# A change to a kernel

A Trainium2 kernel in raw Bass. Each change is traced through the code before it is run; then its result is given, and at the end why.

## The inputs

The reference program's inputs, by name, type and shape:

~~~text
x: float32 [5120, 64]
adj: float32 [5120, 5120]
L0_gnn_W_u: float32 [64, 64]
L0_gnn_diag_u: float32 [2048]
L0_gnn_par_u: float32 [2]
L0_gnn_W_i: float32 [64, 64]
L0_gnn_diag_i: float32 [3072]
L0_gnn_par_i: float32 [2]
L0_gnn_ln_gamma: float32 [64]
L0_gnn_ln_beta: float32 [64]
L1_gnn_W: float32 [64, 64]
L1_gnn_Theta: float32 [64, 64]
L1_gnn_Wq: float32 [64, 64]
L1_gnn_bq: float32 [64]
L1_gnn_Wv: float32 [64, 64]
L1_gnn_bv: float32 [64]
~~~

## The kernel

This version passes the check below. Parts that the changes do not touch are left out, as marked.

~~~python
import concourse.bass as bass
from concourse import mybir
FP32 = mybir.dt.float32
FP32R = mybir.dt.float32r
INT32 = mybir.dt.int32
ALU = mybir.AluOpType
ACT = mybir.ActivationFunctionType
AX = mybir.AxisListType
P = 128
N = 5120
D = 64
NB = N // P
NU = 2048
UB = NU // P
BANK = 512
NQ = N // BANK
PER = BANK // P
CH = 2 * BANK
# ... lines 19 to 23 left out
TGS = NB // 2
T_BUFS = 5
HALF = 4 * N // 2
# ... lines 27 to 30 left out
LOWEST = -3.0e38
def at_least(eng, sem, value):
    if not (isinstance(value, int) and value <= 0):
        eng.wait_ge(sem, value)
def wait_alone(eng, sem, value, other):
    if not isinstance(value, int):
        value = eng.to_reg(value)
        eng.wait_ge(other, 1)
    at_least(eng, sem, value)
class Chain:
    def __init__(self, eng, sem):
        self.eng, self.sem, self.base, self.n = eng, sem, 0, 0
# ... lines 43 to 63 left out
def columns(tensor, first, size):
    return tensor[:, first:first + size] if isinstance(first, int) else tensor[:, bass.ds(first, size)]
# ... lines 66 to 76 left out
    def at(self, name, offset, shape, dt=FP32):
        return self.nc.alloc_sbuf_tensor_at(name, shape, dt, offset=offset)
# ... lines 79 to 87 left out
class Kernel:
    def __init__(self, nc, ins, out):
# ... lines 90 to 94 left out
        self.hp_v = nc.dram_tensor("pruned", (N, N), FP32).ap().rearrange("(b p) n -> b p n", p=P)
        m = Memory(nc)
        region = [m.take(4 * N) for _ in range(9)]
        self.ring = [m.at(f"ring{r}", region[r], [P, N]) for r in range(RING_A)]
        self.work = [m.at(f"work{r}", region[4 + r], [P, N]) for r in range(2)]
        self.stat_op = m.at("stat_op", region[6], [P, N], FP32R)
        self.mov_hi = m.at("mov_hi", region[7], [P, N], FP32R)
        self.mov_lo = m.at("mov_lo", region[8], [P, N], FP32R)
        self.colsum = m.at("colsum", region[6], [P, 3 * BANK])
# ... lines 104 to 111 stand in the diff
        self.emb = m.at("emb", region[6] + HALF, [P, NB, D])
        self.xin = m.at("xin", region[7], [P, NB, D])
        self.xc = m.at("xc", region[7] + HALF, [P, NB, D])
# ... lines 115 to 121 stand in the diff
        self.w_ui = [m.at(f"w_{c}", o + 8 * BANK + 4 * P + j * 4 * D, [D, D]) for j, c in enumerate("ui")]
        self.beta = m.at("beta", o + 8 * BANK + 4 * P + 8 * D, [P, D])
        o = region[8]
        self.w_vw = m.at("w_vw", o, [P, 2, 2 * D])
        self.vw = m.at("vw", o + 1024, [P, 2, 2 * D])
        self.h2_t = m.at("h2_t", o + 2560, [P, 2 * P])
        self.n_t = m.at("n_t", o + 3584, [P, P])
# ... lines 129 to 133 left out
        self.n_t4 = [m.at(f"n_t4{r}", region[4] + r * 4 * BANK, [D, BANK]) for r in range(2)]
        self.msg = m.at("msg", region[8], [P, NB, D])
# ... lines 136 to 140 left out
        self.n1 = m.new("n1", [P, NB, D])
        self.ident = m.new("ident", [P, P])
        self.sel = m.new("sel", [P, P])
        self.stat_blk = [m.new(f"stat_blk{r}", [P, P], FP32R) for r in range(2)]
        self.e_blk = [m.new(f"e_blk{r}", [P, D]) for r in range(2)]
        self.w_q8 = m.new("w_q8", [P, 2, 2 * D])
        self.b_q2 = m.new("b_q2", [P, 1])
        self.b_q8 = m.new("b_q8", [P, 1])
        self.ones = m.new("ones", [P, 1])
# ... lines 150 to 152 left out
        self.rows = m.new("rows", [P, NB])
# ... lines 154 to 165 left out
        self.pair = [m.new(f"pair{j}", [P, 2, 1]) for j in range(3)]
# ... lines 167 to 174 left out
        self.ps = nc.alloc_psum_tensor("ps", [P, 8 * BANK], FP32)
        self.constants = self.sem("constants")
    def sem(self, name):
        assert name not in self.sems, name
        self.sems[name] = self.spare.pop(0) if self.spare else self.nc.alloc_semaphore(name)
        return self.sems[name]
    def fresh_semaphores(self):
        used = {sem.num: sem for name, sem in self.sems.items() if name != "constants"}
        with self.nc.Block() as block:
            @block.gpsimd
            def _(pool):
                first = min(used)
                for n in range(min(used), max(used) + 1):
                    if n + 1 not in used:
                        pool.sem_clear(range(first, n + 1))
                        first = n + 2
            for engine in (block.sync, block.scalar, block.vector, block.tensor):
                @engine
                def _(eng):
                    eng.wait_ge(self.constants, 1)
        self.sems = {"constants": self.constants}
# ... lines 196 to 198 left out
    def bank(self, b, cols=BANK, first=0, rows=slice(0, P)):
        return self.ps[rows, b * BANK + first:b * BANK + first + cols]
    def half_acc(self, q, cols=BANK, first=0):
        return self.bank(q // 2, cols, first, slice(D * (q % 2), D * (q % 2) + D))
# ... lines 203 to 217 left out
def column_pass(k, tag, src, operand, ring, down=False, resident=False, degrees=False,
# ... lines 219 to 223 left out
    with nc.Block() as block:
        @block.sync
        def _(sp):
            if "sync" in first:
                first["sync"](sp)
            load_ring(k, sp, src, loaded, used, ring, down, resident)
        @block.gpsimd
        def _(pool):
            if "gpsimd" in first:
                first["gpsimd"](pool)
        @block.scalar
        def _(act):
            if "scalar" in first:
                first["scalar"](act)
            def place(s, r, turn):
                if "scalar" in between and isinstance(s, int) and s < ring:
                    between["scalar"](act, s)
                if not (isinstance(s, int) and s < 2):
                    act.wait_ge(used, s - 1)
                nc.scalar.activation(k.e_blk[r % 2][:], block_of(operand, NB - 1 - s if down else s),
                                     ACT.Copy).then_inc(placed, 1)
            steps(act, place, ring, NB)
        @block.vector
        def _(dve):
            if "vector" in first:
                first["vector"](dve)
        @block.tensor
        def _(pe):
            if "tensor" in first:
                first["tensor"](pe)
            def product(s, r, turn):
# ... lines 255 to 260 left out
                for q in range(NQ):
                    done = nc.tensor.matmul(k.half_acc(q), k.e_blk[r % 2][:], rows[:, q * BANK:(q + 1) * BANK],
                                            start=begin, stop=True, skip_group_check=True)
                if degrees:
                    for q in range(NQ):
                        done = nc.tensor.matmul(k.bank(5 + q // 4, rows=slice(32 * (q % 4), 32 * (q % 4) + 1)),
# ... lines 267 to 270 left out
def by_blocks(k, tag, wide, tall, scale=None):
# ... lines 272 to 274 left out
    with nc.Block() as block:
        @block.scalar
        def _(act):
            for b in range(NQ // 2):
                nc.scalar.activation(wide[:, b * BANK:(b + 1) * BANK], k.bank(b), ACT.Copy).then_inc(out, 1)
        @block.tensor
        def _(pe):
            for b in range(NQ // 2):
                pe.wait_ge(out, b + 1)
                at_least(pe, read, b - 1)
                for m in range(PER):
                    c = b * BANK + m * P
                    done = nc.tensor.transpose(k.bank(6 + b % 2, P, m * P), wide[:, c:c + P], k.ident[:])
                done.then_inc(turned, 1)
        @block.vector
        def _(dve):
            for b in range(NQ // 2):
                dve.wait_ge(turned, b + 1)
                for h in range(2):
                    src = k.bank(6 + b % 2).rearrange("p (m h d) -> p m h d", h=2, d=D)[:, :, h, :]
                    if scale is None:
                        done = nc.vector.tensor_copy(tall_v[:, b, h], src)
                    else:
                        s = scale[:].rearrange("p (q h m) -> p q h m", h=2, m=PER)[:, b, h]
                        done = nc.vector.tensor_tensor(tall_v[:, b, h], src,
# ... lines 300 to 302 left out
def embed_and_columns(k):
# ... lines 304 to 312 left out
    HT_BANKS, HW_BANK, DIAG_BANK = (5, 6), 7, 0
# ... lines 314 to 355 left out
    def vector(dve):
        link = Chain(dve, own)
        def norm(part):
# ... lines 359 to 368 left out
            nc.vector.tensor_scalar(rows, rows, 1.0 / D, LN_EPS, ALU.mult, ALU.add).then_inc(ln_var, 1)
# ... lines 370 to 374 left out
        def embed(part):
# ... lines 376 to 379 left out
            nc.vector.tensor_tensor(k.emb[:, b, :], k.emb[:, b, :], k.h[:, b, :], ALU.add).then_inc(e_ready, 1)
# ... lines 381 to 395 left out
    def weights_products(pe, part):
        pe.wait_ge(h_ready, part + 1)
        at_least(pe, ht_copied, 2 * part)
        for j in range(2):
            for m in range(PER):
                done = nc.tensor.transpose(k.bank(HT_BANKS[j], P, m * P, slice(0, D)),
                                           k.h[:, part * BP + j * PER + m, :], k.ident[:])
            done.then_inc(ht_done, 1)
        pe.wait_ge(ht_copied, 2 * part + 2)
        at_least(pe, e_ready, part)
        for n in range(BP):
            done = nc.tensor.matmul(k.bank(HW_BANK, D, n * D), k.h_t[n // PER][:, n % PER * P:(n % PER + 1) * P],
                                    k.w_ui[0 if part * BP + n < UB else 1][:], start=True, stop=True)
        done.then_inc(hw_done, 1)
    def tensor(pe):
        pe.wait_ge(pool_own, 3)
        pe.wait_ge(s_par, N_PAR * 16)
        nc.tensor.transpose(k.bank(DIAG_BANK, NB), k.diag_rows[:], k.ident[0:NB, 0:NB]).then_inc(diag_t, 1)
# ... lines 414 to 421 left out
def network_and_features(k):
    nc, i = k.nc, k.i
    s_par, zeroed = k.sem("feature_weights"), k.sem("feature_zeros")
    loaded, used = k.sem_list("pair_loaded", RING_A), k.sem("pair_used")
    t_ready, t_copied = k.sem("transposed"), k.sem("transposed_copied")
    h2_done, h2_copied = k.sem("h2_done"), k.sem("h2_copied")
    back, back_read = k.sem("h2_back"), k.sem("h2_back_read")
# ... lines 429 to 445 stand in the diff
    with nc.Block() as block:
        @block.sync
        def _(sp):
            sp.wait_ge(zeroed, 3)
            for dst, src in ((k.gamma[:], i["ln_gamma"].partition_broadcast(P)),
# ... lines 451 to 453 left out
                             (k.w_q8[0:D, 0, 0:D], i["Wq"]), (k.w_q8[0:D, 0, D:2 * D], i["Wq"]),
                             (k.w_q8[D:P, 1, 0:D], i["Wq"]), (k.w_q8[D:P, 1, D:2 * D], i["Wq"]),
# ... lines 456 to 461 left out
        def _(pool):
            nc.gpsimd.memset(k.w_vw[:], 0.0).then_inc(zeroed, 1)
            nc.gpsimd.memset(k.b_vw[:], 0.0).then_inc(zeroed, 1)
            nc.gpsimd.memset(k.w_q8[:], 0.0).then_inc(zeroed, 1)
            def save(t, r, turn):
                pool.wait_ge(n_ready, t + 1)
                nc.gpsimd.tensor_copy(pair_of(k.n1, t), k.ln_out[:]).then_inc(n_saved, 1)
            steps(pool, save, 1, PAIRS)
        @block.scalar
        def _(act):
            def step(p, r, turn):
                now = not (isinstance(p, int) and p == PAIRS)
                before = not (isinstance(p, int) and p == 0)
                def copy_group(g):
                    act.wait_ge(t_ready, TGS * p + g + 1)
                    nc.scalar.activation(k.adj_t[g % T_BUFS][:], k.bank(bank_of[g]), ACT.Copy).then_inc(t_copied, 1)
                for g in range(TGS):
                    if before and g == 1:
                        act.wait_ge(h2_done, p)
                        at_least(act, back, p - 1)
                        nc.scalar.activation(k.h2_t[:], k.bank(H2_BANK, 2 * P), ACT.Copy).then_inc(h2_copied, 1)
                    if now:
                        copy_group(g)
                    if before and g in ROOTS_AT:
                        act.wait_ge(var, 2 * (p - 1) + ROOTS_AT.index(g) + 1)
                        nc.scalar.activation(k.pair[1][:], k.pair[0][:], ACT.Sqrt).then_inc(root, 1)
                    if before and g == N_AT:
                        act.wait_ge(nt_done, p)
                        nc.scalar.activation(k.n_t[:], k.bank(NT_BANK, P), ACT.Copy).then_inc(nt_copied, 1)
                    if before and g == V_AT + 2:
                        act.wait_ge(v_ready, p)
                        for j in range(2):
                            b = NB - 2 - 2 * (p - 1) + j
                            nc.scalar.activation(k.xw_sq[:, 0:D], k.vw[:, j, D:2 * D], ACT.Square,
                                                 accum_out=columns(k.ssq_xw, b, 1)).then_inc(xw_own, 1)
                            act.wait_ge(xw_own, 4 * (p - 1) + 2 * j + 1)
# ... lines 498 to 503 stand in the diff
            link = Chain(dve, own)
            two = [P, 2, D]
# ... lines 506 to 511 stand in the diff
                    link(nc.vector.bn_stats(k.bn[j][:], k.ln_in[:, j, :]), k.constants)
                for j in range(2):
                    link(nc.vector.bn_aggr(k.mv[:, j, :], k.bn[j][:]), k.constants)
                nc.vector.tensor_scalar(k.pair[0][:], k.mv[:, :, 1:2], LN_EPS, None, ALU.add).then_inc(var, 1)
                dve.wait_ge(root, 2 * t + which + 1)
                inv_sqrt(nc, link, k.pair[1][:], k.pair[0][:], k.pair[1][:], k.pair[2][:])
                link(nc.vector.tensor_tensor(k.ln_out[:], k.ln_in[:], k.mv[:, :, 0:1].to_broadcast(two), ALU.subtract))
                link(nc.vector.tensor_tensor(k.ln_out[:], k.ln_out[:], k.pair[1][:].to_broadcast(two), ALU.mult))
            def step(t, r, turn):
                link.restart(2 + OPS * t)
                dve.wait_ge(back, t + 1)
                nc.vector.tensor_copy(k.ln_in[:], k.bank(BACK_BANK, P)).then_inc(back_read, 1)
                dve.wait_ge(back_read, t + 1)
                at_least(dve, n_saved, t)
                at_least(dve, nt_done, t)
                at_least(dve, xw_own, 4 * t)
                norm(t, 0)
                link(nc.vector.tensor_tensor(k.ln_out[:], k.ln_out[:], k.gamma[:].unsqueeze(1).to_broadcast(two), ALU.mult), k.constants)
                link(nc.vector.tensor_tensor(k.ln_in[:], k.ln_out[:], pair_of(k.x1, t), ALU.add), k.constants)
                norm(t, 1)
                nc.vector.tensor_scalar(k.ln_out[:], k.ln_out[:], 0.0, None, ALU.max).then_inc(n_ready, 1)
                wait_alone(dve, n_ready, t + 1, k.constants)
                link(nc.vector.tensor_copy(pair_of(k.x1, t), k.ln_in[:]))
                dve.wait_ge(v_done, t + 1)
                at_least(dve, used, 2 * t)
# ... lines 537 to 542 stand in the diff
        def _(pe):
            def slots(r):
                b = (NB - 2 - 2 * r) % RING_A
                return k.ring[b], k.ring[b + 1]
            def step(p, r, turn):
                now = not (isinstance(p, int) and p == PAIRS)
                before = not (isinstance(p, int) and p == 0)
                blocks, old = slots(r), slots((r - 1) % PAIR_SLOTS)
                def bank_free(event):
                    e = last_in_bank(event, before)
                    if e == "back":
                        pe.wait_ge(back_read, p)
                    elif e == "n":
# ... lines 556 to 563 stand in the diff
                    if g == 0 and c == 0:
                        for j in (1, 0):
                            wait_loaded(pe, loaded, 2 * r + 1 - j, turn, True)
                    for j in range(2):
                        col = (2 * g + c) * P
                        done = nc.tensor.transpose(k.bank(bank_of[g], P, (2 * c + j) * P),
                                                   blocks[j][:, col:col + P], k.ident[:])
                    if c == 1:
                        done.then_inc(t_ready, 1)
                def product(q, g):
                    pe.wait_ge(t_copied, TGS * q + g + 1)
                    if g == 0:
                        at_least(pe, h2_copied, q)
                    for c in range(2):
                        done = nc.tensor.matmul(k.bank(H2_BANK, 2 * P, 0, slice(D * c, D * c + D)), k.col[:, 2 * g + c, :],
                                                k.adj_t[g % T_BUFS][:, 2 * P * c:2 * P * (c + 1)],
                                                start=g == 0, stop=g == TGS - 1)
                    if g == TGS - 1:
                        done.then_inc(h2_done, 1)
                def features(n):
# ... lines 584 to 586 left out
                    for q in range(2 * n % NQ, 2 * n % NQ + 2):
                        done = nc.tensor.matmul(k.half_acc(q), k.vw[:, j, 0:D], old[j][:, q * BANK:(q + 1) * BANK],
                                                start=isinstance(p, int) and p == 1 and n < NQ // 2, stop=True,
                                                skip_group_check=True)
                    if n % (NQ // 2) == NQ // 2 - 1:
                        done.then_inc(used, 1)
                unit = 0
                for g in range(TGS):
# ... lines 595 to 605 left out
                    if before and g == BACK_AT:
                        pe.wait_ge(h2_copied, p)
                        bank_free("back")
                        for j in range(2):
                            done = nc.tensor.matmul(k.bank(BACK_BANK, D, j * D), k.h2_t[:, j * P:(j + 1) * P],
                                                    k.sel[:, 0:D], start=True, stop=True)
                        done.then_inc(back, 1)
                    if before and g == N_AT:
                        pe.wait_ge(n_ready, p)
                        bank_free("n")
                        nc.tensor.transpose(k.bank(NT_BANK, P), k.ln_out[:].rearrange("p j d -> p (j d)"),
                                            k.ident[:]).then_inc(nt_done, 1)
                    if before and g == V_AT:
                        pe.wait_ge(nt_copied, p)
# ... lines 620 to 702 stand in the diff
                nc.vector.tensor_copy(k.conn[:], k.rows[:]).then_inc(var, 1)
                dve.wait_ge(var, which)
                dve.wait_ge(root, which)
                inv_sqrt(nc, link, k.rows2[:], k.rows[:], k.rows2[:], k.rows3[:])
# ... lines 707 to 716 left out
def score_products(k, pe, out, stationary, ch):
    for part, begin in ((k.mov_hi, True), (k.mov_lo, False)):
        for h in range(2):
            c = ch * CH + h * BANK
            done = k.nc.tensor.matmul(out[:, h * BANK:(h + 1) * BANK], stationary[:], part[:, c:c + BANK],
                                      start=begin, stop=not begin)
    return done
SUM_BANKS = ((0, 4), (16, 3), (28, 3))
def softmax_pass(k, tag, attention, first_slot, loaded, ready, following=None, first_sync=None):
# ... lines 726 to 732 left out
    LAG = 2
    def rows_of(r):
        return k.ring[(first_slot + r) % RING_A]
    with nc.Block() as block:
        @block.sync
        def _(sp):
            if first_sync is not None:
                first_sync(sp)
            def load(s, r, turn):
                if isinstance(s, int) and s < RING_A:
                    return
                wait_alone(sp, used, s - RING_A + 1, k.constants)
# ... lines 745 to 752 left out
        def _(pool):
            def step(s, r, turn):
                if not (isinstance(s, int) and s < 2):
                    pool.wait_ge(scored, NCH * (s - 1))
                c = s * P
                if attention:
                    nc.gpsimd.tensor_copy(k.stat_blk[r % 2][:], columns(k.stat_op, c, P)).then_inc(stat_ready, 2)
                else:
                    for half, part in ((slice(0, D), k.mov_hi), (slice(D, P), k.mov_lo)):
                        src = part[half, c:c + P] if isinstance(c, int) else part[half, bass.ds(c, P)]
                        nc.gpsimd.tensor_copy(k.stat_blk[r % 2][half, :], src).then_inc(stat_ready, 1)
            steps(pool, step, RING_A, NB)
        @block.tensor
        def _(pe):
            def step(s, r, turn):
                now = not (isinstance(s, int) and s >= NB)
                before = attention and not (isinstance(s, int) and s < LAG)
                if now:
                    pe.wait_ge(stat_ready, 2 * s + 2)
                for ch in range(NCH):
# ... lines 773 to 775 left out
                    if before and ch % 2 == 0:
# ... lines 777 to 781 left out
                        for h in range(4):
                            c = (first_block + h * per) * P
                            done = nc.tensor.matmul(k.bank(4 + ch // 2, per * P, rows=slice(32 * h, 32 * h + 1)),
                                                    k.rz_blk[(r - LAG) % 2][:], rows_of(r - LAG)[:, c:c + per * P],
                                                    start=isinstance(s, int) and s == LAG, stop=True, skip_group_check=True)
                if before:
                    done.then_inc(summed, 1)
            steps(pe, step, RING_A, NB + (LAG if attention else 0), tail=LAG if attention else 0)
        @block.scalar
        def _(act):
            def step(s, r, turn):
                act.wait_ge(neg_max, s + 1)
                w = rows_of(r)
                nc.scalar.activation(w[:], w[:], ACT.Exp, bias=k.nmax[r % 2][:],
                                     accum_out=columns(k.z, s, 1)).then_inc(exp_done, 1)
            steps(act, step, RING_A, NB)
        @block.vector
        def _(dve):
# ... lines 800 to 805 left out
            def step(s, r, turn):
# ... lines 807 to 813 left out
                for ch in range(NCH):
                    cols = slice(ch * CH, (ch + 1) * CH)
                    wait_alone(dve, scored, NCH * s + ch + 1, k.constants)
                    nc.vector.tensor_tensor_reduce(out=rows[:, cols], in0=scores(k, r, ch, bufs), in1=rows[:, cols],
                                                   scale=1.0, scalar=LOWEST, op0=ALU.mult, op1=ALU.max,
# ... lines 819 to 835 left out
        nc.tensor.transpose(k.bank(self.banks[0], P, rows=slice(0, 1)), column[:], k.ident[:]).then_inc(self.row, 1)
# ... lines 837 to 847 left out
def component_mask(k, tag, layer):
# ... lines 849 to 853 left out
    hi_done, lo_done = k.sem(f"{tag}_hi"), k.sem(f"{tag}_lo")
    groups = NB // PER
    with nc.Block() as block:
        @block.scalar
        def _(act):
            for bank in range(2):
                cols = SUM_BANKS[bank][1] * P
                nc.scalar.activation(k.colsum[:, bank * BANK:bank * BANK + cols], k.bank(4 + bank, cols), ACT.Copy)\
                  .then_inc(out, 1)
            act.wait_ge(top.out, 1)
            nc.scalar.activation(k.rows3[:], k.rows[:], ACT.Exp, bias=k.one[1][:], accum_out=k.one[0][:]).then_inc(total.column, 1)
            for g in range(groups):
                act.wait_ge(xn_turned, g + 1)
                nc.scalar.activation(k.mov_hi[:, g * BANK:(g + 1) * BANK], k.bank(4 + g % 4), ACT.Copy).then_inc(hi_done, 1)
        @block.tensor
        def _(pe):
            pe.wait_ge(out, 3)
            for bank, (_, per) in enumerate(SUM_BANKS):
                for m in range(per):
                    c = bank * BANK + m * P
                    done = nc.tensor.transpose(k.bank(bank, P, m * P), k.colsum[:, c:c + P], k.ident[:])
# ... lines 875 to 877 left out
            for g in range(groups):
                pe.wait_ge(xn_ready, g + 1)
                at_least(pe, lo_done, g - 3)
                for m in range(PER):
                    done = nc.tensor.transpose(k.bank(4 + g % 4, P, m * P), k.xn4[g % 4][:, m].rearrange("p t d -> p (t d)"),
# ... lines 883 to 885 left out
        def _(dve):
            cols = SUM_BANKS[2][1] * P
# ... lines 888 to 910 left out
            for g in range(groups):
                if g + AHEAD < groups:
                    norm_rows(g + AHEAD)
                cols = slice(g * BANK, (g + 1) * BANK)
# ... lines 915 to 925 left out
        def _(dve):
            link = Chain(dve, own)
            link(nc.vector.reciprocal(k.rz[:], k.z[:]))
            link(nc.vector.tensor_tensor(k.rows[:], k.rz[:], k.comp_mask[:], ALU.mult))
            nc.vector.reduce_max(k.one[0][:], k.rows[:], AX.X).then_inc(top.column, 1)
            top.vector(dve, k.one[1])
            link(nc.vector.tensor_scalar(k.flag[:], k.one[1][0:1, :], THRESHOLDS[layer] * 0.999, None, ALU.is_ge))
        @block.tensor
        def _(pe):
            top.tensor(pe, k.one[0])
def prune_pass(k, tag, threshold):
# ... lines 937 to 942 left out
    with nc.Block() as block:
        @block.sync
        def _(sp):
            def store(s, r):
                wait_alone(sp, pruned, s + 1, k.constants)
# ... lines 948 to 960 left out
        def _(pool):
            def step(s, r, turn):
                if not (isinstance(s, int) and s < 2):
                    pool.wait_ge(scored, NCH * (s - 1))
                c = s * P
                for half, part in ((slice(0, D), k.mov_hi), (slice(D, P), k.mov_lo)):
                    src = part[half, c:c + P] if isinstance(c, int) else part[half, bass.ds(c, P)]
                    nc.gpsimd.tensor_copy(k.stat_blk[r % 2][half, :], src).then_inc(stat_ready, 1)
            steps(pool, step, RING_B, NB)
        @block.tensor
        def _(pe):
            def step(s, r, turn):
                pe.wait_ge(stat_ready, 2 * s + 2)
                for ch in range(NCH):
                    at_least(pe, masked, NCH * s + ch - bufs + 1)
                    score_products(k, pe, scores(k, r, ch, bufs), k.stat_blk[r % 2], ch).then_inc(scored, 1)
            steps(pe, step, RING_B, NB)
        @block.scalar
        def _(act):
            def step(s, r, turn):
                act.wait_ge(neg_max, s + 1)
                w = k.work[r % 2]
                nc.scalar.activation(w[:], w[:], ACT.Exp, bias=k.nmax[r % 2][:],
                                     accum_out=columns(k.z, s, 1)).then_inc(exp_done, 1)
            steps(act, step, RING_B, NB)
        @block.vector
        def _(dve):
            def finish(s, r):
                w, inverse = k.work[(r - 1) % 2], k.rz_blk[(r - 1) % 2]
                wait_alone(dve, exp_done, s, k.constants)
                nc.vector.reciprocal(inverse[:], columns(k.z, s - 1, 1)).then_inc(own, 1)
                wait_alone(dve, own, 2 * s - 1, k.constants)
                nc.vector.tensor_scalar(w[:], w[:], inverse[:], threshold, ALU.mult, ALU.is_ge).then_inc(own, 1)
                wait_alone(dve, own, 2 * s, k.constants)
                nc.vector.scalar_tensor_tensor(w[:], w[:], columns(k.comp_mask, s - 1, 1), k.ring[(r - 1) % RING_B][:],
                                               ALU.mult, ALU.mult, accum_out=columns(k.conn, s - 1, 1)).then_inc(pruned, 1)
            def step(s, r, turn):
# ... lines 998 to 1001 left out
                at_least(dve, stored[r % 2], 32 * turn + 16 * (r // 2))
                for ch in range(NCH):
                    cols = slice(ch * CH, (ch + 1) * CH)
                    wait_alone(dve, scored, NCH * s + ch + 1, k.constants)
                    nc.vector.tensor_tensor_reduce(out=k.work[r % 2][:, cols], in0=scores(k, r, ch, bufs),
                                                   in1=k.ring[r][:, cols], scale=1.0, scalar=LOWEST, op0=ALU.mult,
                                                   op1=ALU.max, accum_out=k.mx[:, ch:ch + 1]).then_inc(masked, 1)
                dve.wait_ge(masked, NCH * (s + 1))
                nc.vector.tensor_reduce(k.nmax[r % 2][:], k.mx[:], AX.X, ALU.max, negate=True).then_inc(neg_max, 1)
                dve.wait_ge(neg_max, s + 1)
# ... lines 1012 to 1017 stand in the diff
    product, consumed = k.sem(f"{tag}_product"), k.sem(f"{tag}_consumed")
    groups = NB // PER
    with nc.Block() as block:
        @block.scalar
        def _(act):
            if scalar_before is not None:
                scalar_before(act)
            for g in range(groups):
                act.wait_ge(turned, g + 1)
                at_least(act, product, g - 1)
                nc.scalar.activation(k.n_t4[g % 2][:], k.bank(g % 2, rows=slice(0, D)), ACT.Copy).then_inc(copied, 1)
        @block.tensor
        def _(pe):
            pe.wait_ge(ready, 1)
            for g in range(groups + 1):
                if g < groups:
                    at_least(pe, copied, g - 1)
                    for m in range(PER):
                        done = nc.tensor.transpose(k.bank(g % 2, P, m * P, slice(0, D)), src[:, g * PER + m, :], k.ident[:])
                    done.then_inc(turned, 1)
                if g >= 1:
# ... lines 1039 to 1041 left out
                    for m in range(PER):
                        done = nc.tensor.matmul(k.bank(bank + f % 2, cols, m * cols), k.n_t4[f % 2][:, m * P:(m + 1) * P],
                                                weights, start=True, stop=True)
                    done.then_inc(product, 1)
        @block.vector
        def _(dve):
            if before is not None:
                before(dve)
            nc.vector.tensor_copy(k.one[0][:], k.ones[:]).then_inc(ready, 1)
            for g in range(groups):
                dve.wait_ge(product, g + 1)
                view = k.bank(bank + g % 2, PER * cols).rearrange("p (m c) -> p m c", m=PER)
                consume(dve, g, view).then_inc(consumed, 1)
            dve.wait_ge(consumed, groups)
def values(k, tag):
# ... lines 1057 to 1060 left out
        def _(sp):
            for dst, src in ((k.g_w[:, 0:D], i["Wv"]), (k.g_w[:, D:2 * D], i["W"]),
                             (k.g_b[:], i["bv"].partition_broadcast(P))):
                sp.dma_start(dst, src).then_inc(weights, 16)
            sp.wait_ge(weights, 48)
    state = {}
    def before(dve):
# ... lines 1068 to 1087 left out
        def _(sp):
            sp.dma_start(k.g_w[:, 0:D], i["W"]).then_inc(weights, 16)
            sp.wait_ge(weights, 16)
        @block.tensor
        def _(pe):
            top.tensor(pe, k.one[0])
            total.tensor(pe, k.one[0])
        @block.scalar
        def _(act):
            act.wait_ge(top.out, 1)
            nc.scalar.activation(k.rows3[:], k.rows[:], ACT.Exp, bias=k.one[1][:], accum_out=k.one[0][:])\
              .then_inc(total.column, 1)
            act.wait_ge(var, 1)
            nc.scalar.activation(k.structural[:], k.z[:], ACT.Sqrt).then_inc(root, 1)
# ... lines 1102 to 1123 left out
def edge_degrees(k, tag):
    nc = k.nc
    out, moved, turned, own = k.sem(f"{tag}_out"), k.sem(f"{tag}_moved"), k.sem(f"{tag}_turned"), k.sem(f"{tag}_own")
    with nc.Block() as block:
        @block.scalar
        def _(act):
            for h in range(4):
                cols = BANK * (3 if h < 2 else 2)
                nc.scalar.activation(k.colsum[32 * h:32 * h + 1, 0:cols], k.bank(5, cols, rows=slice(32 * h, 32 * h + 1)),
                                     ACT.Copy).then_inc(out, 1)
        @block.sync
        def _(sp):
            sp.wait_ge(out, 4)
            for q in range(NQ):
                src = k.colsum[32 * (q % 4):32 * (q % 4) + 1, q // 4 * BANK:(q // 4 + 1) * BANK]
                sp.dma_start(k.colsum_rows[PER * q:PER * (q + 1), :], src.rearrange("p (m c) -> p m c", m=PER))\
                  .then_inc(moved, 16)
        @block.tensor
        def _(pe):
            pe.wait_ge(moved, NQ * 16)
            nc.tensor.transpose(k.bank(5, NB), k.colsum_rows[:], k.ident[0:NB, 0:NB]).then_inc(turned, 1)
        @block.vector
        def _(dve):
            link = Chain(dve, own)
            dve.wait_ge(turned, 1)
            link(nc.vector.tensor_scalar(k.rows[:], k.bank(5, NB), EPS, None, ALU.max))
            link(nc.vector.reciprocal(k.rz[:], k.rows[:]))
def row_pass(k, tag):
# ... lines 1152 to 1154 left out
    with nc.Block() as block:
        @block.sync
        def _(sp):
            load_ring(k, sp, k.hp_v, loaded, used, RING_B, True, True)
        @block.scalar
        def _(act):
            def step(s, r, turn):
                for q in range(NQ):
                    act.wait_ge(turned, NQ * s + q + 1)
                    nc.scalar.activation(k.adj_t[q % 4][:], k.bank(q % 4), ACT.Copy).then_inc(copied, 1)
            steps(act, step, RING_B, NB)
        @block.vector
        def _(dve):
            def step(s, r, turn):
                wait_alone(dve, used, s + 1, k.constants)
                b = NB - 1 - s
                nc.vector.tensor_copy(k.g_dv[:], columns(k.structural, b, 1)).then_inc(read, 1)
                wait_alone(dve, read, 2 * s + 1, k.constants)
                nc.vector.tensor_scalar(block_of(k.msg, b), k.bank(6 + r % 2, D), k.g_dv[:], None, ALU.mult)\
                  .then_inc(read, 1)
                dve.wait_ge(read, 2 * s + 2)
            steps(dve, step, RING_B, NB)
        @block.tensor
        def _(pe):
            def step(s, r, turn):
# ... lines 1180 to 1182 left out
                for q in range(NQ + 2):
                    if q < NQ:
                        at_least(pe, copied, NQ * s + q - 3)
                        for m in range(PER):
                            c = q * BANK + m * P
                            done = nc.tensor.transpose(k.bank(q % 4, P, m * P), rows[:, c:c + P], k.ident[:])
                        done.then_inc(turned, 1)
                    if q >= 2:
                        f = q - 2
                        pe.wait_ge(copied, NQ * s + f + 1)
                        for m in range(PER):
                            done = nc.tensor.matmul(k.bank(6 + r % 2, D), k.adj_t[f % 4][:, m * P:(m + 1) * P],
                                                    k.tall[:, f * PER + m, :], start=f == 0 and m == 0,
                                                    stop=f == NQ - 1 and m == PER - 1)
                done.then_inc(used, 1)
            steps(pe, step, RING_B, NB)
def remaining_edges(k, tag, layer):
# ... lines 1200 to 1208 left out
    def before(dve):
        state["link"] = Chain(dve, own)
    def consume(dve, g, view):
        b = slice(g * PER, (g + 1) * PER)
        if layer == 0:
            return nc.vector.tensor_scalar(k.n1[:, b, :], view, 0.0, None, ALU.max)
        state["link"](nc.vector.tensor_scalar(k.tall[:, b, :], view, 0.0, None, ALU.max))
        return nc.vector.tensor_tensor(k.x1[:, b, :], k.x1[:, b, :], k.tall[:, b, :], ALU.add)
    rows_times(k, f"{tag}_out", k.msg, k.theta[:], 2, D, consume, before)
def program(nc, ins, out):
# ... lines 1219 to 1225 stand in the diff
    stored = k.sem("x1_stored")
    def store(sp):
        sp.dma_start(k.out_v, k.x1[:]).then_inc(stored, 16)
    softmax_pass(k, "edge", False, NB % RING_A, edge_loaded, False, first_sync=store)
    any_edge(k, "flag", 0)
    with nc.Block() as block:
        @block.sync
        def _(sp):
            sp.wait_ge(stored, 16)
    edges_left = nc.values_load(k.flag[0:1, 0:1], min_val=0, max_val=1)
    with nc.If(edges_left > 0):
        k.fresh_semaphores()
        remaining_edges(k, "l0", 0)
# ... lines 1239 to 1245 stand in the diff
            def _(sp):
                for s in range(RING_A):
                    sp.dma_start(k.ring[s][:], k.adj_v[s]).then_inc(first_rows[s], 16)
        softmax_pass(k, "l1_att", True, 0, first_rows, False)
# ... lines 1250 to 1253 left out
        with nc.Block() as block:
            @block.sync
            def _(sp):
                sp.dma_start(k.out_v, k.x1[:]).then_inc(result, 16)
                sp.wait_ge(result, 16)
# ... lines 1259 to 1277 left out
~~~

## The check

Each version is built for the chip and then run in the instruction-level simulator with its race detector on. The run must end, and the outputs must be finite and agree with the reference within bounds. A version can fail by a data race, a semaphore race, a deadlock, NaN or inf, wrong values, a read of memory that it has not written, or a refusal by the build. The simulator fills memory that was never written with NaN and refuses most reads of bytes that still belong to an earlier tile.

## Change 1, to the kernel above

~~~diff
--- before.py
+++ after.py
@@ -104,8 +104,6 @@
         self.colsum_rows = m.at("colsum_rows", region[6] + 12 * BANK, [NB, P])
         self.xn4 = [m.at(f"xn4{r}", region[6] + (12 + 4 * r) * BANK + 4 * P, [P, PER, 2, D]) for r in range(4)]
         self.n_t8 = [m.at(f"n_t8{r}", region[6] + (NQ - 2 + r) * 4 * BANK, [P, BANK]) for r in range(2)]
-        self.sel_half = m.at("sel_half", region[7] + (NQ - 1) * 4 * BANK, [P, 2, P])
-        self.features_t = m.at("features_t", region[8] + HALF, [P, N // 2])
         self.wide = m.at("wide", region[5], [P, N // 2])
         self.tall = m.at("tall", region[5] + HALF, [P, NB, D])
         self.h = m.at("h", region[6], [P, NB, D])
@@ -115,7 +113,7 @@
         self.sq = m.at("sq", region[8], [P, NB, D])
         self.col_t = m.at("col_t", region[7], [P, N // 2])
         self.col = m.at("col", region[7] + HALF, [P, NB, D])
-        self.adj_t = [m.at(f"adj_t{g}", region[6] + g * 4 * BANK, [P, BANK]) for g in range(T_BUFS)]
+        self.adj_t = [m.at(f"adj_t{g}", region[7] + g * 4 * BANK, [P, BANK]) for g in range(T_BUFS)]
         o = region[8] + HALF
         self.h_t = [m.at(f"h_t{r}", o + r * 4 * BANK, [D, BANK]) for r in range(2)]
         self.diag_rows = m.at("diag_rows", o + 8 * BANK, [NB, P])
@@ -429,17 +427,20 @@
     var, root, own = k.sem("pair_var"), k.sem("pair_root"), k.sem("pair_own")
     n_ready, n_saved = k.sem("n_ready"), k.sem("n_saved")
     nt_done, nt_copied = k.sem("nt_done"), k.sem("nt_copied")
+    q_done, q_hi, q_lo, scaled = k.sem("q_done"), k.sem("q_hi"), k.sem("q_lo"), k.sem("wq_scaled")
     v_done, v_ready, xw_own = k.sem("v_done"), k.sem("v_ready"), k.sem("xw_own")
     N_PAR = 13
-    BACK_AT, ROOTS_AT, N_AT, V_AT = 2, (5, 9), 13, 14
+    BACK_AT, ROOTS_AT, N_AT, V_AT, Q_AT = 2, (5, 9), 13, 14, 16
     FEATURE_UNITS = [0] * 15 + [2] * 5
     order = list(range(BACK_AT + 1)) + ["back"] + list(range(BACK_AT + 1, N_AT + 1)) + ["n"] \
-        + list(range(N_AT + 1, V_AT + 1)) + ["v"] + list(range(V_AT + 1, TGS))
+        + list(range(N_AT + 1, V_AT + 1)) + ["v"] + list(range(V_AT + 1, Q_AT + 1)) + ["q"] \
+        + list(range(Q_AT + 1, TGS))
+    assert len(order) % 2 == 0
     bank_of = {event: 5 + j % 2 for j, event in enumerate(order)}
     def last_in_bank(event, before):
         earlier = [e for e in order[:order.index(event)] if bank_of[e] == bank_of[event] and (before or isinstance(e, int))]
         return earlier[-1] if earlier else None
-    BACK_BANK, NT_BANK, V_BANK, H2_BANK = bank_of["back"], bank_of["n"], bank_of["v"], 7
+    BACK_BANK, NT_BANK, V_BANK, Q_BANK, H2_BANK = bank_of["back"], bank_of["n"], bank_of["v"], bank_of["q"], 7
     def pair_of(tensor, p):
         b = NB - 2 - 2 * p
         return tensor[:, b:b + 2, :] if isinstance(b, int) else tensor[:, bass.ds(b, 2), :]
@@ -498,6 +499,10 @@
                             nc.scalar.activation(k.xw_sq[:, 0:D], k.ln_out[:, j, :], ACT.Square,
                                                  accum_out=columns(k.sq_n, b, 1)).then_inc(xw_own, 1)
                             act.wait_ge(xw_own, 4 * (p - 1) + 2 * j + 2)
+                    if before and g == Q_AT + 1:
+                        act.wait_ge(q_done, p)
+                        nc.scalar.activation(columns(k.stat_op, (NB - 2 * p) * P, 2 * P), k.bank(Q_BANK, 2 * P), ACT.Identity,
+                                             bias=k.b_q8[:], scale=1.0).then_inc(q_hi, 1)
             steps(act, step, 1, PAIRS + 1, tail=1)
         @block.vector
         def _(dve):
@@ -506,6 +511,7 @@
             dve.wait_ge(s_par, N_PAR * 16)
             link(nc.vector.tensor_scalar(k.b_q8[:], k.b_q2[:], 1.0 / 8, None, ALU.mult))
             link(nc.vector.tensor_scalar(k.w_q8[:], k.w_q8[:], 1.0 / 8, None, ALU.mult))
+            nc.vector.tensor_copy(k.pair[2][:], k.ones[:].unsqueeze(1).to_broadcast([P, 2, 1])).then_inc(scaled, 1)
             OPS = 25
             def norm(t, which):
                 for j in range(2):
@@ -537,6 +543,11 @@
                 at_least(dve, xw_own, 4 * t)
                 nc.vector.tensor_tensor(k.vw[:], k.bank(V_BANK, 4 * D).rearrange("p (j c) -> p j c", j=2),
                                         k.b_vw[:].unsqueeze(1).to_broadcast([P, 2, 2 * D]), ALU.add).then_inc(v_ready, 1)
+                wait_alone(dve, q_hi, t + 1, k.constants)
+                low, cols = slice(D, P), (NB - 2 - 2 * t) * P
+                op = k.stat_op[low, cols:cols + 2 * P] if isinstance(cols, int) else k.stat_op[low, bass.ds(cols, 2 * P)]
+                nc.vector.scalar_tensor_tensor(op, k.bank(Q_BANK, 2 * P, rows=low), k.b_q8[low, :], op.bitcast(FP32),
+                                               ALU.add, ALU.subtract).then_inc(q_lo, 1)
                 assert link.n == OPS, link.n
             steps(dve, step, 1, PAIRS)
         @block.tensor
@@ -556,8 +567,10 @@
                         pe.wait_ge(nt_copied, p)
                     elif e == "v":
                         pe.wait_ge(v_ready, p)
+                    elif e == "q":
+                        pe.wait_ge(q_lo, p)
                     elif now:
-                        at_least(pe, t_copied, TGS * p + (0 if e is None else e + 1))
+                        at_least(pe, t_copied, TGS * p + (event - 1 if e is None else e + 1))
                 def transposes(g, c):
                     if c == 0:
                         bank_free(g)
@@ -620,83 +633,43 @@
                         bank_free("v")
                         nc.tensor.matmul(k.bank(V_BANK, 4 * D), k.n_t[:], k.w_vw[:].rearrange("p j c -> p (j c)"),
                                          start=True, stop=True).then_inc(v_done, 1)
+                    if before and g == Q_AT:
+                        bank_free("q")
+                        for j in range(2):
+                            done = nc.tensor.matmul(k.bank(Q_BANK, P, j * P), k.w_q8[:, j, :], k.n_t[:], start=True, stop=True)
+                        done.then_inc(q_done, 1)
                 if not before:
                     pe.wait_ge(s_par, N_PAR * 16)
+                    pe.wait_ge(scaled, 1)
             steps(pe, step, PAIR_SLOTS, PAIRS + 1, peel=1, tail=1)
-def attention_operands(k, tag):
+def features_operand(k, tag):
     nc = k.nc
-    out, doubled, halves = k.sem(f"{tag}_features_out"), k.sem(f"{tag}_doubled"), k.sem(f"{tag}_sel_halves")
-    hi_done, lo_done = k.sem(f"{tag}_hi"), k.sem(f"{tag}_lo")
-    nt_done, nt_copied, q_done = k.sem(f"{tag}_nt"), k.sem(f"{tag}_nt_copied"), k.sem(f"{tag}_q")
-    q_hi, q_lo = k.sem(f"{tag}_q_hi"), k.sem(f"{tag}_q_lo")
+    hi_done, lo_done, moved = k.sem(f"{tag}_hi"), k.sem(f"{tag}_lo"), k.sem(f"{tag}_lo_moved")
     own, var, root = k.sem(f"{tag}_own"), k.sem(f"{tag}_squares"), k.sem(f"{tag}_roots")
-    groups = NB // (2 * PER)
-    def q_columns(g, j, rows=slice(0, P)):
-        cols = k.stat_op[rows, g * 2 * BANK:(g + 1) * 2 * BANK]
-        return cols.rearrange("p (i j c) -> p i j c", i=PER, j=2)[:, :, j, :]
-    def q_bank(j, rows=slice(0, P)):
-        return k.bank(2 + j, rows=rows).rearrange("p (i c) -> p i c", i=PER)
-    with nc.Block() as block:
-        @block.gpsimd
-        def _(pool):
-            nc.gpsimd.memset(k.sel_half[:], 0.0).then_inc(halves, 1)
-            pool.wait_ge(halves, 1)
-            for j in range(2):
-                rows = slice(D * j, D * j + D)
-                nc.gpsimd.tensor_copy(k.sel_half[rows, j, :], k.sel[rows, :]).then_inc(halves, 1)
+    def half(q):
+        return slice(D * (q % 2), D * (q % 2) + D)
+    def chunk(q):
+        return slice(q * BANK, (q + 1) * BANK)
+    with nc.Block() as block:
         @block.scalar
         def _(act):
-            for b in range(NQ // 2):
-                nc.scalar.activation(k.features_t[:, b * BANK:(b + 1) * BANK], k.bank(b), ACT.Copy).then_inc(out, 1)
-            for g in range(groups):
-                act.wait_ge(nt_done, g + 1)
-                at_least(act, q_done, 2 * (g - 1))
-                nc.scalar.activation(k.n_t8[g % 2][:], k.bank(g % 2), ACT.Copy).then_inc(nt_copied, 1)
-                for q in (2 * g, 2 * g + 1):
-                    act.wait_ge(doubled, q + 1)
-                    nc.scalar.activation(k.mov_hi[:, q * BANK:(q + 1) * BANK], k.bank(5 + q % 2), ACT.Copy).then_inc(hi_done, 1)
-                act.wait_ge(q_done, 2 * (g + 1))
-                for j in range(2):
-                    nc.scalar.activation(q_columns(g, j), q_bank(j), ACT.Identity, bias=k.b_q8[:], scale=1.0).then_inc(q_hi, 1)
+            for q in range(NQ):
+                for rows in (half(q), half(q + 1)):
+                    nc.scalar.activation(k.mov_hi[rows, chunk(q)], k.half_acc(q), ACT.Copy).then_inc(hi_done, 1)
             for which in range(2):
                 act.wait_ge(var, which + 1)
                 nc.scalar.activation(k.rows2[:], k.rows[:], ACT.Sqrt).then_inc(root, 1)
-        @block.tensor
-        def _(pe):
-            pe.wait_ge(out, NQ // 2)
-            for g in range(groups + 1):
-                if g < groups:
-                    at_least(pe, nt_copied, g - 1)
-                    for m in range(PER):
-                        b = g * 2 * PER + 2 * m
-                        done = nc.tensor.transpose(k.bank(g % 2, P, m * P), k.n1[:, b:b + 2, :].rearrange("p j d -> p (j d)"),
-                                                   k.ident[:])
-                    done.then_inc(nt_done, 1)
-                    pe.wait_ge(halves, 3)
-                    for q in (2 * g, 2 * g + 1):
-                        at_least(pe, lo_done, q - 1)
-                        nc.tensor.matmul(k.bank(5 + q % 2), k.sel_half[:, q % 2, :],
-                                         k.features_t[:, q // 2 * BANK:(q // 2 + 1) * BANK],
-                                         start=True, stop=True).then_inc(doubled, 1)
-                    pe.wait_ge(nt_copied, g + 1)
-                    at_least(pe, q_lo, 2 * g)
-                    for j in range(2):
-                        nc.tensor.matmul(k.bank(2 + j), k.w_q8[:, j, :], k.n_t8[g % 2][:], start=True, stop=True)\
-                          .then_inc(q_done, 1)
+        @block.gpsimd
+        def _(pool):
+            for q in range(NQ):
+                pool.wait_ge(lo_done, q + 1)
+                nc.gpsimd.tensor_copy(k.mov_lo[half(q + 1), chunk(q)], k.mov_lo[half(q), chunk(q)]).then_inc(moved, 1)
         @block.vector
         def _(dve):
-            for g in range(groups):
-                for q in (2 * g, 2 * g + 1):
-                    cols = slice(q * BANK, (q + 1) * BANK)
-                    dve.wait_ge(hi_done, q + 1)
-                    nc.vector.tensor_tensor(k.mov_lo[:, cols], k.bank(5 + q % 2), k.mov_hi[:, cols].bitcast(FP32),
-                                            ALU.subtract).then_inc(lo_done, 1)
-                low = slice(D, P)
-                for j in range(2):
-                    dve.wait_ge(q_hi, 2 * g + j + 1)
-                    nc.vector.scalar_tensor_tensor(q_columns(g, j, low), q_bank(j, low), k.b_q8[low, :],
-                                                   q_columns(g, j, low).bitcast(FP32), ALU.add, ALU.subtract)\
-                      .then_inc(q_lo, 1)
+            for q in range(NQ):
+                dve.wait_ge(hi_done, 2 * q + 1)
+                nc.vector.tensor_tensor(k.mov_lo[half(q), chunk(q)], k.half_acc(q),
+                                        k.mov_hi[half(q), chunk(q)].bitcast(FP32), ALU.subtract).then_inc(lo_done, 1)
             link = Chain(dve, own)
             def norms(squares, which):
                 link(nc.vector.tensor_scalar(k.rows[:], squares, NORM_MIN, None, ALU.max))
@@ -1012,6 +985,49 @@
                 if not (isinstance(s, int) and s == 0):
                     finish(s, r)
             steps(dve, step, RING_B, NB + 1, peel=RING_B, tail=1)
+def queries(k, tag):
+    nc = k.nc
+    nt_done, nt_copied, q_done = k.sem(f"{tag}_nt"), k.sem(f"{tag}_nt_copied"), k.sem(f"{tag}_q")
+    q_hi, q_lo = k.sem(f"{tag}_q_hi"), k.sem(f"{tag}_q_lo")
+    groups = NB // (2 * PER)
+    def q_columns(g, j, rows=slice(0, P)):
+        cols = k.stat_op[rows, g * 2 * BANK:(g + 1) * 2 * BANK]
+        return cols.rearrange("p (i j c) -> p i j c", i=PER, j=2)[:, :, j, :]
+    def q_bank(j, rows=slice(0, P)):
+        return k.bank(2 + j, rows=rows).rearrange("p (i c) -> p i c", i=PER)
+    with nc.Block() as block:
+        @block.scalar
+        def _(act):
+            for g in range(groups):
+                act.wait_ge(nt_done, g + 1)
+                at_least(act, q_done, 2 * (g - 1))
+                nc.scalar.activation(k.n_t8[g % 2][:], k.bank(g % 2), ACT.Copy).then_inc(nt_copied, 1)
+                act.wait_ge(q_done, 2 * (g + 1))
+                for j in range(2):
+                    nc.scalar.activation(q_columns(g, j), q_bank(j), ACT.Identity, bias=k.b_q8[:], scale=1.0).then_inc(q_hi, 1)
+        @block.tensor
+        def _(pe):
+            for g in range(groups):
+                at_least(pe, nt_copied, g - 1)
+                for m in range(PER):
+                    b = g * 2 * PER + 2 * m
+                    done = nc.tensor.transpose(k.bank(g % 2, P, m * P), k.n1[:, b:b + 2, :].rearrange("p j d -> p (j d)"),
+                                               k.ident[:])
+                done.then_inc(nt_done, 1)
+                pe.wait_ge(nt_copied, g + 1)
+                at_least(pe, q_lo, 2 * g)
+                for j in range(2):
+                    nc.tensor.matmul(k.bank(2 + j), k.w_q8[:, j, :], k.n_t8[g % 2][:], start=True, stop=True)\
+                      .then_inc(q_done, 1)
+        @block.vector
+        def _(dve):
+            low = slice(D, P)
+            for g in range(groups):
+                for j in range(2):
+                    dve.wait_ge(q_hi, 2 * g + j + 1)
+                    nc.vector.scalar_tensor_tensor(q_columns(g, j, low), q_bank(j, low), k.b_q8[low, :],
+                                                   q_columns(g, j, low).bitcast(FP32), ALU.add, ALU.subtract)\
+                      .then_inc(q_lo, 1)
 def rows_times(k, tag, src, weights, bank, cols, consume, before=None, scalar_before=None):
     nc = k.nc
     ready, turned, copied = k.sem(f"{tag}_ready"), k.sem(f"{tag}_turned"), k.sem(f"{tag}_copied")
@@ -1219,7 +1235,7 @@
     k = Kernel(nc, ins, out)
     embed_and_columns(k)
     network_and_features(k)
-    attention_operands(k, "att")
+    features_operand(k, "att")
     edge_loaded = k.sem_list("edge_loaded", RING_A)
     softmax_pass(k, "att", True, 0, k.sem_list("att_loaded", RING_A), True, following=edge_loaded)
     component_mask(k, "comp", 0)
@@ -1239,7 +1255,8 @@
         k.fresh_semaphores()
         values(k, "l1_v")
         column_pass(k, "l1_edge", k.adj_v, k.tall, RING_B)
-        attention_operands(k, "l1_att")
+        features_operand(k, "l1_att")
+        queries(k, "l1_att_q")
         first_rows = k.sem_list("l1_att_loaded", RING_A)
         with nc.Block() as block:
             @block.sync
~~~

### Trace

1. Hunks in order.
- `sel_half` (region 7) and `features_t` (region 8) go.
- `adj_t`, five [P, 512] buffers, moves from region 6 to region 7.
- `network_and_features` gains `q_done, q_hi, q_lo, scaled`, `Q_AT = 16`, an event "q" in `order`, and `Q_BANK`.
- ACT writes two blocks of `stat_op` at g = 17.
- DVE adds a copy into `pair[2]` that raises `scaled`, and a low-half subtraction raising `q_lo`.
- PE changes the wait for e None, adds a "q" case and two matmuls on `w_q8`, and waits on `scaled`.
- `attention_operands` becomes `features_operand`: ACT writes `mov_hi` twice per q, DVE `mov_lo` once, Pool copies the other half.
- `queries` is new, called for layer 1 only.

2. Addresses. A region is 20480 bytes and HALF is 10240. `adj_t` takes 5 × 2048 = 10240, so region 7 bytes 0 to 10239. `col`, read by `product`, starts at byte 10240 and just clears it. `col_t` overlaps, but the printed network never reads it. `stat_op` now fills all of region 6 during the network. `h` and `emb` live there, and no printed network line reads them. In `row_pass`, `adj_t` lies over `mov_hi`, whose last printed use before it is the prune pass. Declarations 129-133 and 136-140 are left out, so an alias there cannot be judged.

3. Event table. `order` is 0,1,2,back,3..13,n,14,v,15,16,q,17,18,19: 24 entries. Even positions are in bank 5, odd in bank 6. So back is at position 3 (bank 6), n at 15 (6), v at 17 (6), q at 20 (5), 17 at 21 (6), 18 at 22 (5), 19 at 23 (6).

4. Is the weakened first wait enough? Event 0 of step p reuses bank 5, last filled by event 18 of step p-1. The wait is `TGS * p - 1`; at p = 1 that is 19, so groups 0 to 18 are copied. Event 1 reuses bank 6 after event 19 and waits 20. At p = 0 the values are -1 and 0, which `at_least` skips. Exactly the needed counts.

5. Middle of a step with `before`. Event 4 follows back and waits `back_read`. Event n follows 12 (t_copied 13 of the step). v waits `nt_copied`. Event 16, position 19, waits `v_ready`. q, position 20, follows 15 and waits `TGS*p + 16`. Event 17 follows 16. Event 18 follows q and waits `q_lo >= p`. Event 19 follows 17. At p = 0, event 16 falls back to 12 and event 18 to 15, since string events are dropped. All consistent.

6. Tail, p = PAIRS, where `now` is false and an integer e gives no wait. back needs the old event 19 gone from bank 6. It waits `h2_copied >= p`, which needs `h2_done` p, whose last product waited for t_copied of group 19. n reuses the bank of back; `n_ready` comes after the DVE read. q uses bank 5, whose last group was copied for that same product. Covered.

7. Does event 18 make a cycle? PE at g = 18 waits `q_lo`. DVE needs `q_hi`; ACT produces it at g = 17 after `copy_group(17)`. That needs event 17's transposes, which wait only for group 16's copy. ACT at g = 16 waits `v_ready` p, from a DVE stage ahead of q. PE issued the q matmuls at g = 16. PE lines 595-605 are left out, but products look at groups already transposed. No cycle shows.

8. Content of q. `n_t` rows are (j d). `w_q8[:, j, :]` is [128,128] with Wq twice in half j, zeros elsewhere. Its product with `n_t` is block j's query in both row halves, at columns j*P. Both matmuls use start=True in one bank, but each is complete alone and their columns are disjoint. Cleared bits do not matter, as the Trainium skill's PSUM page says only bits are cleared, not data. ACT at p = 1 writes columns 38*128, 256 wide; DVE at t = 0 uses (40-2)*128. At p = 20 and t = 19 both are 0. All 40 blocks are covered.

9. Who has written `w_q8` and `b_q8`? DVE scales both through `link`, then the copy raises `scaled`, and PE waits on it at the end of step 0, ahead of any q matmul. ACT's bias read follows `q_done`, hence `scaled`. `own` still holds 2 before the steps, matching `link.restart(2 + OPS * t)`; the q instruction uses no link, so `OPS = 25` holds. `pair[2]` is later rewritten by `inv_sqrt` with no wait on `scaled`. Between them DVE waits on `root`, which follows the completion of a later DVE instruction on a strict FIFO engine. `by_blocks` likewise signals two copies through the last one.

10. Reuse of `n_t`: ACT overwrites it after `nt_done` p+1, which PE reaches after the q matmuls, and matmuls complete in program order. `stat_op` low rows: DVE waits `q_hi` before the in-place subtraction. Its operands start at partition 64, with only one tensor from PSUM, so this is legal.

11. `features_operand`. For each q, ACT reads `half_acc(q)` twice: first into `half(q)`, count 2q+1, then into `half(q+1)`. DVE waits 2q+1 and reads `mov_hi[half(q)]`, already written. Pool waits `lo_done >= q+1`, then copies into the other half, which nobody else writes. For q = 0, 5 and 9 each chunk gets both halves of both tensors. The 64-partition shift starts at 0 or 64. The Pool source and destination are both in SBUF.

12. Bank question. When DVE reads bank q//2 in rows `half(q)`, ACT may still be in its second read of the same rows. For q = 0 both can read bank 0, partitions 0 to 63. The PSUM page of the Trainium skill says reads against reads collide on silicon. No line orders them. The data has no writer in that block, so as a memory race the pair is benign; it matters only if the simulator's detector models read-read collisions, which nothing printed settles. This stays open.

13. `queries`. At g = 4, `q_columns` covers bytes 16384 to 20479 of region 6, where both `n_t8` buffers are. ACT waits `q_done >= 10` first, so the last matmul has read them. Banks 2 and 3 held features until the previous block ended. `at_least(pe, q_lo, 2 * g)` guards their reuse. `q_hi` at 2g+1 lets DVE read bank 2 while ACT reads bank 3. Semaphore names with tag `l1_att_q` are distinct, and the total drops.

14. Weighing. Bank rotation, counts, block indices and weight readiness all agree. The riskiest new access is DVE's read of `half_acc(q)` beside ACT's second read. `dve.wait_ge(hi_done, 2 * q + 1)` orders the data but not the bank. With no writer involved, the forecast is a pass, and a bank-conflict report is the main alternative.

Verdict before the run: it passes the check (chance of passing: 68 in 100).

### Result

The version failed with a data race.

~~~text
PsumBankConflict: PSUM bank conflict (core 0): DVE READ(ps) and the earlier Activation READ(ps) both use PSUM bank 0, partitions 0-31, and nothing orders them: the earlier instruction is Activation instruction #649 and engine DVE is only synchronized with Activation instructions through #648.
Prior Instruction I-2755 : ACT Activation out=[dt.float32r@mov_hi_58_set+327680:[[5120, 64], [1, 512]]] in=[dt.float32@ps_set:[[4096, 64], [1, 512]], 0, 1, 0] func=ActivationFunctionType.Copy  update:S[att_hi]++1
Current Instruction I-2803 : DVE TensorTensor wait:S[att_hi]>=1 out=[dt.float32r@mov_lo_59_set:[[5120, 64], [1, 512]]] in=[dt.float32@ps_set:[[4096, 64], [1, 512]], dt.float32@mov_hi_58_set:[[5120, 64], [1, 512]]] op=AluOpType.subtract  update:S[att_lo]++1
~~~

## Trying a fix

Step 12 found it: `DVE TensorTensor` waits only for `att_hi` >= 1, while ACT's second read, #649 (`mov_hi` output +327680), shares PSUM bank 0, partitions 0-31. The wait must count both copies of each q, hence `2 * q + 2`; other printed ACT and DVE pairs are ordered.

~~~diff
--- before.py
+++ after.py
@@ -668,5 +668,5 @@
         def _(dve):
             for q in range(NQ):
-                dve.wait_ge(hi_done, 2 * q + 1)
+                dve.wait_ge(hi_done, 2 * q + 2)
                 nc.vector.tensor_tensor(k.mov_lo[half(q), chunk(q)], k.half_acc(q),
                                         k.mov_hi[half(q), chunk(q)].bitcast(FP32), ALU.subtract).then_inc(lo_done, 1)
~~~

Both ACT reads of `half_acc(q)` now precede the DVE read. ACT's next reads, for q + 1, use the other 64 partitions or the next bank, so they cannot conflict. The count ends at 20, exactly what ACT raises, and ACT waits for nobody in that loop, so no deadlock arises. The remaining risk is a second fault in the later network, the layer 1 `queries` block or a left-out line, which this early stop hid. Chance of passing: 85 in 100.

The patched version passed the check.

The run confirms that counting both copies ends the bank conflict and that the check finds no second fault behind it; the patched version was not run on a chip. The patch cures the fault. It gives up the overlap of ACT's second copy with the subtraction of the same q. The code would allow another way: the second half of `mov_hi` could be copied from its first half in SBUF, as Pool does for `mov_lo`, with a wait for that half.

## Why change 1 failed

The rule that decides is in the message and in the Trainium skill's PSUM page alike: two engines may not use one bank and quadrant at once, reads against reads included. Before the change `attention_operands` had one ACT read of `k.bank(5 + q % 2)` per q and one rise of `hi_done`, so `dve.wait_ge(hi_done, q + 1)` covered every read of that q. On a chip an overlap would do harm: the page gives error 1004 and wrong data for colliding ScalarE and VectorE reads.

The trace in hindsight. Step 12 had the exact pair, bank and partitions, and wrote "No line orders them". That the pair is "benign" "as a memory race" holds, since "The data has no writer in that block". The false part is that it "matters only if the simulator's detector models read-read collisions". Step 12 itself cites the PSUM page for such reads colliding on silicon: they raise `PSUM_COLLISION` and mostly return wrong data, so the pair matters on a chip whatever the detector models, writer or no writer. Step 14 repeated the error with "With no writer involved, the forecast is a pass". Setting `2 * q + 1` beside two increments per q was enough before the run.

Step 11 went over the same wait and checked only that `mov_hi[half(q)]` was written, not the bank.

The counts in step 4 hold: events 0 and 1 wait for 19 and 20 at p = 1, and their values at p = 0 are -1 and 0. Step 9 orders the `pair[2]` rewrite through `root`, which follows the `var` that a later DVE instruction raises on completion; the patched version keeps these lines and passed.

To carry over. When two engines use one PSUM bank and quadrant, check that every access of the one is ordered before or after every access of the other, by a wait or a chain of waits, and not only the access that produced the data. Two reads collide as well.
